# A change to a kernel

A Trainium2 kernel in raw Bass. Each change is traced through the code before it is run; then its result is given, and at the end why.

## The inputs

The reference program's inputs, by name, type and shape:

~~~text
L0_attn_x: float32 [4, 2048, 256]
L0_attn_norm_w: float32 [256]
L0_attn_norm_b: float32 [256]
L0_attn_in_proj_w: float32 [1024, 256]
L0_attn_conv_w_f: float32 [512, 1, 4]
L0_attn_conv_b_f: float32 [512]
L0_attn_x_proj_w_f: float32 [48, 512]
L0_attn_dt_proj_w_f: float32 [512, 16]
L0_attn_dt_proj_b_f: float32 [512]
L0_attn_A_log_f: float32 [512, 16]
L0_attn_D_f: float32 [512]
L0_attn_conv_w_r: float32 [512, 1, 4]
L0_attn_conv_b_r: float32 [512]
L0_attn_x_proj_w_r: float32 [48, 512]
L0_attn_dt_proj_w_r: float32 [512, 16]
L0_attn_dt_proj_b_r: float32 [512]
L0_attn_A_log_r: float32 [512, 16]
L0_attn_D_r: float32 [512]
L0_attn_out_proj_w: float32 [256, 512]
L0_ffn_attn_norm_w: float32 [256]
L0_ffn_ffn_norm_w: float32 [256]
L0_ffn_wq: float32 [256, 256]
L0_ffn_wk: float32 [64, 256]
L0_ffn_wv: float32 [64, 256]
L0_ffn_wo: float32 [256, 256]
L0_ffn_gate_w: float32 [8, 256]
L0_ffn_expert_w: float32 [8, 256, 256]
~~~

## The kernel

This version passes the check below. Parts that the changes do not touch are left out, as marked.

~~~python
import concourse.bass as bass
from concourse import mybir
from contextlib import ExitStack
F32 = mybir.dt.float32
BF16 = mybir.dt.bfloat16
ALU = mybir.AluOpType
ACT = mybir.ActivationFunctionType
AX = mybir.AxisListType
P = 128
C = 256
CK = C // P
CH = 512
# ... lines 13 to 17 left out
DI, DS, DTR = 512, 16, 16
DM = DI // P
TAPS = 4
HALO = TAPS - 1
WIN = CH + 2 * HALO
UNITS = DM * DS
class Phase:
# ... lines 25 to 28 left out
    def sb(self, name, shape, dtype=F32):
        return self.ctx.enter_context(self.nc.sbuf_tensor(f"{self.tag}_{name}", shape, dtype))
    def sem(self, name):
        self.sems.append(self.nc.alloc_semaphore(f"{self.tag}_{name}"))
        return self.sems[-1]
# ... lines 34 to 44 left out
def hold(eng, sem, value, passed):
    eng.wait_ge(sem, value)
    eng.sem_inc(passed, 1)
def rows(ap, i):
    return ap[bass.ds(i * CH, CH), :].rearrange("(t p) c -> p t c", p=P)
def cols(ap, i):
    return ap[:, bass.ds(i * CH, CH)].rearrange("(m p) t -> p m t", p=P)
def make_constants(nc, ident):
    with Phase(nc, "const") as ph:
        made = ph.sem("made")
# ... lines 55 to 63 left out
    NC = S // CH
# ... lines 65 to 67 left out
        sb, sem = ph.sb, ph.sem
        xs = sb("xs", [P, TT, C])
        tn = sb("tn", [P, TT, C])
        an = sb("an", [P, TT, C])
# ... lines 72 to 88 left out
        dve_passed, sp_passed = sem("dve_passed"), sem("sp_passed")
        t_ready, t_stored, a_ready = sem("t_ready"), sem("t_stored"), sem("a_ready")
        aT_ps, aT_sb, q_ps, k_ps, v_ps = sem("aT_ps"), sem("aT_sb"), sem("q_ps"), sem("k_ps"), sem("v_ps")
        high, rest, mid, low, v_ready = sem("high"), sem("rest"), sem("mid"), sem("low"), sem("v_ready")
        stored = sem("stored")
# ... lines 94 to 151 left out
                def split(i):
                    dve.wait_ge(q_ps, i + 1)
                    dve.wait_ge(high, 2 * i + 1)
                    nc.vector.tensor_tensor(qr[:, :, :], psum[:, 2:4, :], q3[:, 0, :, :], ALU.subtract).then_inc(rest, 1)
                    dve.wait_ge(high, 2 * i + 2)
                    nc.vector.tensor_tensor(kr[:, :], psum[0:KW, 4, :], k3[:, 0, :], ALU.subtract).then_inc(rest, 1)
                    dve.wait_ge(stored, STORES * i)
                    dve.wait_ge(mid, 2 * i + 1)
                    nc.vector.tensor_tensor(q3[:, 2, :, :], qr[:, :, :], q3[:, 1, :, :], ALU.subtract).then_inc(low, 1)
                    dve.wait_ge(mid, 2 * i + 2)
                    nc.vector.tensor_tensor(k3[:, 2, :], kr[:, :], k3[:, 1, :], ALU.subtract).then_inc(low, 1)
# ... lines 163 to 229 left out
def attention(nc, tag, psum, ident, qp, kp, v_in, ao, B, S):
    NT_Q = S // P
    NQB = S // CH
    N = B * KVH
    MROWS = REP * NT_Q
    NBUF = 3
# ... lines 236 to 244 left out
    NP = len(pieces)
    PB = 4
# ... lines 247 to 258 left out
    before = [0]
# ... lines 260 to 277 left out
    place = {use: n for n, use in enumerate(uses)}
# ... lines 279 to 292 left out
    with Phase(nc, tag) as ph:
        sb, sem = ph.sb, ph.sem
# ... lines 295 to 297 left out
        E = sb("e", [P, PB, REP, CH])
# ... lines 299 to 307 left out
        made, loaded = sem("made"), [sem(f"loaded{p}") for p in range(NBUF)]
        m_ps, m_red, n_max, mT_ps = sem("m_ps"), sem("m_red"), sem("n_max"), sem("mT_ps")
        m_high, m_rest, m_mid, m_low, m_in = sem("m_high"), sem("m_rest"), sem("m_mid"), sem("m_low"), sem("m_in")
        sp_passed, pool_passed, pe_passed = sem("sp_passed"), sem("pool_passed"), sem("pe_passed")
        s_ps, e_ready, masked, pv = sem("s_ps"), sem("e_ready"), sem("masked"), sem("pv")
        o_sb, oT_ps, recip, normed, stored = sem("o_sb"), sem("oT_ps"), sem("recip"), sem("normed"), sem("stored")
        BANK_O = 4
# ... lines 315 to 324 left out
                def load(it, par):
                    q, k, v = Q[par], K[par], V[par]
                    row = 0
                    for n in (3, 2, 1):
                        src = qp[bass.ds(it * REP, REP), 0:n, :, :]
                        sp.dma_start(q[row:row + n * HD, :, :], src.rearrange("h p d t -> (p d) h t")).then_inc(loaded[par], 16)
                        for r in range(n):
                            sp.dma_start(k[row + r * HD:row + (r + 1) * HD, :],
                                         kp[bass.ds(it, 1), 3 - n, :, :].rearrange("o d t -> (o d) t")).then_inc(loaded[par], 16)
                        row += n * HD
                    sp.dma_start(v[:, :, 0:HD], v_in[bass.ds(it, 1), :, :].rearrange("o (n p) d -> p (o n) d", p=P)
                                 ).then_inc(loaded[par], 16)
# ... lines 337 to 340 left out
                def store(it, qb):
                    b, g = it // KVH, it % KVH
                    sp.wait_ge(normed, it * NQB + qb + 1)
                    sp.dma_start(ao[bass.ds(b * S + qb * CH, CH), bass.ds(g * REP * HD, REP * HD)]
                                 .rearrange("(t p) c -> p t c", p=P),
                                 on[:, :, :, :].rearrange("p t h d -> p t (h d)")).then_inc(stored, 16)
# ... lines 347 to 547 left out
                def split(it):
                    dve.wait_ge(m_high, it + 1)
                    nc.vector.tensor_tensor(mr[:, :], psum[0:MROWS, turn_bank(("max", 0)), 0:P], m3[:, 0, :], ALU.subtract).then_inc(m_rest, 1)
                    dve.wait_ge(m_mid, it + 1)
                    nc.vector.tensor_tensor(m3[:, 2, :], mr[:, :], m3[:, 1, :], ALU.subtract).then_inc(m_low, 1)
# ... lines 553 to 581 left out
def ffn_out(nc, tag, psum, ident, ao, t_in, x, x_out, w_norm, woT, gateT, expT, n_chunks):
    NP = NE // 2
    GATE = 13
    ADDED0 = 6
    with Phase(nc, tag) as ph:
        sb, sem = ph.sb, ph.sem
# ... lines 588 to 598 left out
        lg, ex, sel = (sb(n, [P, TT, NE]) for n in ("lg", "ex", "sel"))
# ... lines 600 to 609 left out
        w_in, ones, masks, sp_passed = sem("w_in"), sem("ones"), sem("masks"), sem("sp_passed")
# ... lines 611 to 615 left out
        e_ps, added, r_ready, stored = sem("e_ps"), sem("added"), sem("r_ready"), sem("stored")
        BANK_A, BANK_O, BANK_L, BANKS_E = 0, 2, 2, (4, 5, 6, 7)
# ... lines 618 to 627 left out
                def load(i, par, first=False):
                    if not first:
                        hold(sp, aT_ps, i, sp_passed)
                        hold(sp, h_ready, 2 * i, sp_passed)
                    sp.dma_start(aos[:, :, :], rows(ao, i)).then_inc(at_in, 16)
                    sp.dma_start(ts[:, :, :], rows(t_in, i)).then_inc(at_in, 16)
                    if not first:
                        sp.wait_ge(r_ready, TT * (i - 1))
                    sp.dma_start(xs[par][:, :, :], rows(x, i)).then_inc(x_in[par], 16)
# ... lines 637 to 817 left out
def mamba_in(nc, tag, psum, ident, x, base, xp, zs, w_norm, b_norm, inT, B, S):
    NC = S // CH
    n_chunks = B * NC
    with Phase(nc, tag) as ph:
        sb, sem = ph.sb, ph.sem
        xs = sb("xs", [P, TT, C])
        sn = sb("sn", [P, TT, C])
        an = sb("an", [P, TT, C])
        bs = sb("bs", [P, TT, C])
# ... lines 827 to 836 left out
        dve_passed, sp_passed = sem("dve_passed"), sem("sp_passed")
        s_ready, a_ready, b_ready, b_stored = sem("s_ready"), sem("a_ready"), sem("b_ready"), sem("b_stored")
        aT_ps, aT_sb, x_ps, z_ps = sem("aT_ps"), sem("aT_sb"), sem("x_ps"), sem("z_ps")
        x_ready, z_ready, stored, zeroed = sem("x_ready"), sem("z_ready"), sem("stored"), sem("zeroed")
        with nc.Block() as block:
# ... lines 842 to 867 left out
            def _(dve):
                nc.vector.memset(zero[:, :, :], 0.0).then_inc(zeroed, 1)
                def norm(i):
# ... lines 871 to 891 left out
                    for t in range(TT):
                        dve.wait_ge(s_ready, TT * i + t + 1)
                        nc.vector.tensor_scalar(an[:, t, :], sn[:, t, :], rs[:, 1, t:t + 1], None,
                                                ALU.mult).then_inc(a_ready, 1)
                    dve.wait_ge(b_stored, 16 * i)
                    nc.vector.tensor_tensor(bs[:, :, :], xs[:, :, :], sn[:, :, :], ALU.add).then_inc(b_ready, 1)
                norm(0)
                def chunk(i, last):
                    if not last:
                        norm(i + 1)
                    dve.wait_ge(stored, 32 * i)
# ... lines 903 to 907 left out
            def _(pe):
                pe.wait_ge(w_in, 48)
                def chunk(i, last):
                    pe.wait_ge(aT_sb, CK * i)
                    for t in range(TT):
                        pe.wait_ge(a_ready, TT * i + t + 1)
                        for k in range(CK):
                            ins = nc.tensor.transpose(psum[:, k, t * P:(t + 1) * P], an[:, t, k * P:(k + 1) * P],
                                                      ident[:, :])
                    ins.then_inc(aT_ps, 1)
                    pe.wait_ge(aT_sb, CK * (i + 1))
                    for m in range(DM):
                        for half, bank, read, made in ((0, 2, x_ready, x_ps), (1, 4, z_ready, z_ps)):
                            if not (isinstance(i, int) and i == 0 and m < 2):
# ... lines 922 to 926 left out
                            ins.then_inc(made, 1)
# ... lines 928 to 934 left out
            def _(act):
# ... lines 936 to 940 left out
                def chunk(i, last):
                    act.wait_ge(aT_ps, i + 1)
                    act.wait_ge(z_ps, DM * i)
                    for k in range(CK):
                        nc.scalar.activation(aT[:, k, :], psum[:, k, :], ACT.Identity, scale=wn[:, k:k + 1],
                                             bias=bn[:, k:k + 1]).then_inc(aT_sb, 1)
                    if not last:
                        root(i + 1)
                    act.wait_ge(stored, 32 * i)
                    for m in range(DM):
                        act.wait_ge(z_ps, DM * i + m + 1)
                        nc.scalar.activation(zo[:, m, :], psum[:, 4 + m % 2, :], ACT.Silu).then_inc(z_ready, 1)
                root(0)
                looped(act, n_chunks, chunk)
def mamba_scan(nc, tag, psum, ident, reverse, xp, zs, y_other, y_out, conv_w, conv_b, xprojT, dtT, dt_b, a_log, d_w, B, S):
# ... lines 956 to 979 stand in the diff
        u = [sb(f"u{p}", [P, DM, CH]) for p in range(2)]
        dt = [sb(f"dt{p}", [P, DM, CH]) for p in range(2)]
        du = [sb(f"du{p}", [P, DM, CH]) for p in range(2)]
# ... lines 983 to 996 stand in the diff
        if reverse:
            yi = sb("yi", [P, DM, CH])
        cw, cb, tb, dw = sb("cw", [P, DM, TAPS]), sb("cb", [P, DM]), sb("tb", [P, DM]), sb("dw", [P, DM])
        cwd = sb("cwd", [P, DM, TAPS, P])
        dwd = sb("dwd", [P, DM, P])
# ... lines 1002 to 1022 stand in the diff
            if B > 1:
# ... lines 1024 to 1029 stand in the diff
                def load(i):
                    at = place(i)
                    sp.dma_start(win[:, :, :], xp[:, bass.ds(at // NC, 1), bass.ds((at % NC) * CH, WIN)]
                                 .rearrange("(m p) o t -> p m (o t)", p=P)).then_inc(win_in, 16)
# ... lines 1034 to 1062 stand in the diff
            def _(pool):
# ... lines 1064 to 1092 stand in the diff
            def _(pe):
# ... lines 1094 to 1182 stand in the diff
            def _(act):
                act.wait_ge(w_in, 112)
# ... lines 1185 to 1235 stand in the diff
                split(0, 0)
                middle(0, 0)
                for m in range(DM):
# ... lines 1239 to 1302 stand in the diff
                        ins = nc.vector.tensor_scalar(cwd[:, m, j, :], ident[:, :], cw[:, m, j:j + 1], None, ALU.mult)
                ins.then_inc(diags, 1)
                for m in range(DM):
                    ins = nc.vector.tensor_scalar(dwd[:, m, :], ident[:, :], dw[:, m:m + 1], None, ALU.mult)
# ... lines 1307 to 1370 stand in the diff
        ys = [sb(f"ys{p}", [P, DM, CH]) for p in range(2)]
        bs = [sb(f"bs{p}", [P, TT, C]) for p in range(2)]
        res = sb("res", [P, TT, C])
        wo = sb("wo", [P, DM, C])
        w_in, loaded = sem("w_in"), [sem("loaded_even"), sem("loaded_odd")]
        o_ps, added, stored = sem("o_ps"), sem("added"), sem("stored")
# ... lines 1377 to 1380 left out
        with nc.Block() as block:
            @block.sync
            def _(sp):
                def load(i, par, at):
                    sp.dma_start(ys[par][:, :, :], cols(y_in, at)).then_inc(loaded[par], 16)
                    sp.dma_start(bs[par][:, :, :], rows(base, at)).then_inc(loaded[par], 16)
                load(0, 0, 0)
                load(1, 1, 1)
                sp.dma_start(wo[:, :, :], outT.rearrange("(m p) n -> p m n", p=P)).then_inc(w_in, 16)
                def step(i, par):
                    sp.wait_ge(added, 2 * (i + 1))
                    sp.dma_start(rows(x_out, i), res[:, :, :]).then_inc(stored, 16)
                    load(i + 2, par, (i + 2) % n_chunks)
                phase_steps(sp, step)
                sp.wait_ge(stored, 16 * n_chunks)
# ... lines 1396 to 1411 left out
            def _(dve):
                def step(i, par):
                    dve.wait_ge(stored, 16 * i)
                    dve.wait_ge(loaded[par], 32 * (i // 2 + 1))
                    for n in range(2):
                        dve.wait_ge(o_ps, 2 * i + n + 1)
                        nc.vector.tensor_tensor(res[:, 2 * n:2 * n + 2, :],
                                                psum[:, 2 * par + n, :].rearrange("p (t c) -> p t c", t=2),
                                                bs[par][:, 2 * n:2 * n + 2, :], ALU.add).then_inc(added, 1)
                phase_steps(dve, step)
def macaron_block(nc, x, out, f, m, B, S):
    NT, N = B * S, B * S // CH
    scratch = lambda name, shape, dtype=F32: nc.dram_tensor(name, shape, dtype, kind="Internal").ap()
# ... lines 1425 to 1430 left out
    base = scratch("base", (NT, C))
    xp = scratch("xp", (DI, B, S + 2 * HALO))
    zs, y, yz = (scratch(n, (DI, NT)) for n in ("zs", "y", "yz"))
    with ExitStack() as ctx:
        psum = ctx.enter_context(nc.psum_tensor("psum", [P, 8, CH], F32))
        ident = ctx.enter_context(nc.sbuf_tensor("ident", [P, P], F32))
# ... lines 1437 to 1443 left out
        for tag, reverse, other, to in (("f", False, None, y), ("r", True, y, yz)):
# ... lines 1445 to 1448 left out
def kernel(**inputs):
# ... lines 1450 to 1453 left out
    B, S, _ = a["L0_attn_x"].shape
# ... lines 1455 to 1457 left out
    data = {"x": np.ascontiguousarray(a["L0_attn_x"].reshape(B * S, C))}
# ... lines 1459 to 1472 left out
    for part, arrays in (("", data), ("f_", ffn), ("m_", mamba)):
        aps[part] = {k: nc.dram_tensor(f"in_{part}{k}", w.shape, mybir.dt.from_np(w.dtype), kind="ExternalInput").ap()
# ... lines 1475 to 1480 left out
~~~

## The check

Each version is built for the chip and then run in the instruction-level simulator with its race detector on. The run must end, and the outputs must be finite and agree with the reference within bounds. A version can fail by a data race, a semaphore race, a deadlock, NaN or inf, wrong values, a read of memory that it has not written, or a refusal by the build. The simulator fills memory that was never written with NaN and refuses most reads of bytes that still belong to an earlier tile.

## Change 1, to the kernel above

~~~diff
--- before.py
+++ after.py
@@ -956,24 +956,24 @@
     NC = S // CH
     N = B * NC
     BC = 2 * DS
-    SEG = CH + 1
-    NH, CB = 4, 4
-    POOL_N = ()
-    assert NC % 2 == 0 and DS % NH == DS % CB == 0 and len(POOL_N) % 2 == 0 and all(n >= 3 for n in POOL_N)
+    UNIT = [(n, m) for n in range(DS) for m in range(DM)]
+    NH, NCS = 4, 8
+    POOL_N = (3, 6, 9, 12, 15)
     DVE_N = [n for n in range(DS) if n not in POOL_N]
-    data = slice(0, CH) if reverse else slice(1, SEG)
-    SEED = CH if reverse else 0
-    LAST = 0 if reverse else CH
+    assert NC % 2 == 0 and DS % NH == DS % NCS == 0 and all(n >= 3 for n in POOL_N)
+    LAST = 0 if reverse else CH - 1
     flip = slice(None, None, -1) if reverse else slice(None)
-    X0 = 4
-    row_bank = lambda n: 6 + n % 2
-    TAP_SLOTS, S_SILU, S_X, S_DT, S_EXP, S_DU = 7, 8, 9, 10, 12, 13
-    tap_slot = [z * TAP_SLOTS // (TAPS * DM) for z in range(TAPS * DM)]
-    def db_place(n):
-        return 2 if n in POOL_N else DVE_N.index(n) % 2
+    BANK_A, BANK_B, BANK_X = 4, 6, 7
+    PE_DT, PE_CONV, PE_X = 2, 7, 14
+    A_SPLIT, A_MID, A_SOFT, A_EXP, A_LN, A_CONV, A_SILU = 0, 1, 4, 9, 10, 9, 13
+    V_REST, V_LOW = 0, 1
+    G_ADD, G_DU = 10, 11
     def b_count(i, n):
         made = POOL_N if n in POOL_N else DVE_N
         return len(made) * i + sum(z <= n for z in made)
+    def b_turn(par, n):
+        made = POOL_N if n in POOL_N else DVE_N
+        return (par * (len(made) % 2) + made.index(n)) % 2
     with Phase(nc, tag) as ph:
         sb, sem = ph.sb, ph.sem
         win = sb("win", [P, DM, WIN])
@@ -983,14 +983,13 @@
         sp1 = sb("sp1", [P, DM, CH])
         bc = [sb(f"bc{p}", [3 * BC, CH], BF16) for p in range(2)]
         mid0 = sb("mid0", [BC, CH], BF16)
-        rest = sb("rest", [BC, CH])
         xd = sb("xd", [BC + DTR, CH])
-        sel = sb("sel", [3 * BC, BC, P], BF16)
-        db = [sb(f"db{p}", [P, DM, SEG]) for p in range(3 if POOL_N else 2)]
-        dec = [sb(f"dec{p}", [P, DM, SEG]) for p in range(2)]
-        h = [sb(f"h{p}", [P, DM, SEG]) for p in range(NH)]
-        cs = sb("cs", [P, CB, CH])
-        bs = sb("bs", [P, CH]) if POOL_N else None
+        sel = sb("sel", [3 * BC, DS, P], BF16)
+        db = [sb(f"db{p}", [P, DM, CH]) for p in range(2)]
+        dbp = sb("dbp", [P, DM, CH])
+        h = [sb(f"h{p}", [P, DM, CH]) for p in range(NH)]
+        cs = sb("cs", [P, NCS, CH])
+        bs = [sb(f"bs{p}", [P, CH]) for p in range(2)]
         state = sb("state", [P, DS, DM])
         zeros = sb("zeros", [P, DM])
         yo = sb("yo", [P, DM, CH])
@@ -1002,21 +1001,21 @@
         al, an = sb("al", [P, DM, DS]), sb("an", [P, DM, DS])
         wx = sb("wx", [P, DM, BC + DTR])
         wt = sb("wt", [BC + DTR, DI])
+        bcd = [nc.dram_tensor(f"{tag}_bcd{p}", (BC, CH), F32, kind="Internal").ap() for p in range(2)]
         sp_passed = sem("sp_passed")
         w_in, made, a_exp, a_neg, diags = sem("w_in"), sem("made"), sem("a_exp"), sem("a_neg"), sem("diags")
         cleared, win_in, cv_ps, cv_sb, u_ready = sem("cleared"), sem("win_in"), sem("cv_ps"), sem("cv_sb"), sem("u_ready")
         xp_ps, xd_sb, bc_high, bc_rest, bc_mid, bc_low = (sem(n) for n in ("xp_ps", "xd_sb", "bc_high", "bc_rest", "bc_mid", "bc_low"))
-        mid0_sb = sem("mid0_sb")
+        bc_out, c_in, b_in = sem("bc_out"), sem("c_in"), [sem("b_in_even"), sem("b_in_odd")]
         dt_ps, dt_read, logs, dt_ready, du_ready = sem("dt_ps"), sem("dt_read"), sem("logs"), sem("dt_ready"), sem("du_ready")
-        b_ps, c_ps, b_sb, c_sb, decay = sem("b_ps"), sem("c_ps"), sem("b_sb"), sem("c_sb"), sem("decay")
-        dve_b, pool_b, seeded = sem("dve_b"), sem("pool_b"), sem("seeded")
+        b_ps, decay = sem("b_ps"), sem("decay")
+        dve_b, pool_b = sem("dve_b"), sem("pool_b")
         scanned, carried, hc_ready, summed = sem("scanned"), sem("carried"), sem("hc_ready"), sem("summed")
         y_done, y_read, stored = sem("y_done"), sem("y_read"), sem("stored")
         y_in, z_in, y_added = sem("y_in"), sem("z_in"), sem("y_added")
-        CLEARED = 2 + 2
-        HC0 = CB
+        NP = len(POOL_N)
         def place(i):
-            return (2 * N - 1 - i) % N if reverse else i % N
+            return (4 * N - 1 - i) % N if reverse else i % N
         def in_steps(eng, step):
             for r in range(NC):
                 step(r, r % 2, r == 0, r == 0, r == NC - 1)
@@ -1024,6 +1023,8 @@
                 with eng.Fori(0, B - 1) as b:
                     for r in range(NC):
                         step(b * NC + NC + r, r % 2, False, r == 0, r == NC - 1)
+        def chunk_of(i, par, n):
+            return (i, par, n) if n < DS else (i + 1, 1 - par, n - DS)
         with nc.Block() as block:
             @block.sync
             def _(sp):
@@ -1034,29 +1035,58 @@
                 def store(i):
                     hold(sp, y_read, DM * (i + 1), sp_passed)
                     sp.dma_start(cols(y_out, place(i)), yo[:, :, :]).then_inc(stored, 16)
-                def load_z(i):
-                    sp.dma_start(yo[:, :, :], cols(zs, place(i))).then_inc(z_in, 16)
+                def store_bc(i, par):
+                    hold(sp, xd_sb, i + 1, sp_passed)
+                    sp.dma_start(bcd[par], xd[0:BC, :]).then_inc(bc_out, 16)
+                def row_c(i, par, n):
+                    if n == 0:
+                        hold(sp, bc_out, 16 * (i + 1), sp_passed)
+                    sp.dma_start(cs[:, n % NCS, :], bcd[par][DS + n:DS + n + 1, :].to_broadcast([P, CH])).then_inc(c_in, 16)
+                def row_b(i, par, j):
+                    sp.dma_start(bs[(par * (NP % 2) + j) % 2][:, :], bcd[par][POOL_N[j]:POOL_N[j] + 1, :].to_broadcast([P, CH])
+                                 ).then_inc(b_in[(par * (NP % 2) + j) % 2], 16)
                 load(0)
                 for dst, src in ((cw[:, :, :], conv_w), (cb[:, :], conv_b), (tb[:, :], dt_b), (dw[:, :], d_w), (al[:, :, :], a_log),
                                  (wx[:, :, :], xprojT.rearrange("(m p) n -> p m n", p=P)), (wt[BC:BC + DTR, :], dtT)):
                     sp.dma_start(dst, src).then_inc(w_in, 16)
                 if reverse:
                     sp.dma_start(yi[:, :, :], cols(y_other, place(0))).then_inc(y_in, 16)
+                sp.wait_ge(cv_ps, DM)
+                load(1)
+                store_bc(0, 0)
+                for n in range(NCS):
+                    row_c(0, 0, n)
+                for j in range(2):
+                    row_b(0, 0, j)
                 def step(i, par, first, opens, ends):
-                    hold(sp, cv_ps, DM * (i + 1), sp_passed)
-                    load(i + 1)
-                    if not first:
-                        store(i - 1)
-                    if reverse:
-                        if not first:
-                            hold(sp, stored, 16 * i, sp_passed)
-                        load_z(i)
-                        hold(sp, y_added, DM * (i + 1), sp_passed)
-                        sp.dma_start(yi[:, :, :], cols(y_other, place(i + 1))).then_inc(y_in, 16)
+                    for n in range(DS):
+                        if n == 0:
+                            hold(sp, cv_ps, DM * (i + 2), sp_passed)
+                            load(i + 2)
+                        if n == 1:
+                            store_bc(i + 1, 1 - par)
+                        if n == 3 and not first:
+                            store(i - 1)
+                        if n == 5 and reverse:
+                            if not first:
+                                hold(sp, stored, 16 * i, sp_passed)
+                            sp.dma_start(yo[:, :, :], cols(zs, place(i))).then_inc(z_in, 16)
+                            hold(sp, y_added, DM * (i + 1), sp_passed)
+                            sp.dma_start(yi[:, :, :], cols(y_other, place(i + 1))).then_inc(y_in, 16)
+                        hold(sp, hc_ready, DS * i + n + 1, sp_passed)
+                        row_c(*chunk_of(i, par, n + NCS))
+                        if n in POOL_N:
+                            hold(sp, pool_b, b_count(i, n), sp_passed)
+                            j = POOL_N.index(n) + 2
+                            row_b(*((i, par, j) if j < NP else (i + 1, 1 - par, j - NP)))
                 in_steps(sp, step)
                 store(N - 1)
                 sp.wait_ge(stored, 16 * N)
-                sp.wait_ge(win_in, 16 * (N + 1))
+                sp.wait_ge(win_in, 16 * (N + 2))
+                sp.wait_ge(bc_out, 16 * (N + 1))
+                sp.wait_ge(c_in, 16 * (DS * N + NCS))
+                for p in range(2):
+                    sp.wait_ge(b_in[p], 16 * len(range(p, NP * N + 2, 2)))
                 if reverse:
                     sp.wait_ge(y_in, 16 * (N + 1))
             @block.gpsimd
@@ -1064,29 +1094,34 @@
                 pool.wait_ge(made, 1)
                 for part in range(3):
                     nc.gpsimd.affine_select(out=sel[:, :, :], in_=sel[:, :, :], compare_op=ALU.not_equal, fill=1.0,
-                                            base=-part * BC, pattern=[[-1, BC], [0, P]], channel_multiplier=1).then_inc(made, 1)
+                                            base=-part * BC, pattern=[[-1, DS], [0, P]], channel_multiplier=1).then_inc(made, 1)
                     pool.wait_ge(made, part + 2)
-                pool.sem_inc(hc_ready, HC0)
+                def softplus(i, par):
+                    pool.wait_ge(logs, 2 * (i + 1))
+                    nc.gpsimd.tensor_tensor(dt[par][:, :, :], sp1[:, :, :], dt[par][:, :, :], ALU.add).then_inc(dt_ready, 1)
                 def times_u(i, par):
                     pool.wait_ge(dt_ready, i + 1)
                     pool.wait_ge(u_ready, i + 1)
                     nc.gpsimd.tensor_tensor(du[par][:, :, :], dt[par][:, :, :], u[par][:, :, :], ALU.mult).then_inc(du_ready, 1)
                 def times_b(i, par, n):
-                    pool.wait_ge(b_sb, b_count(i, n))
-                    pool.wait_ge(scanned, DS * i + n - 3)
-                    nc.gpsimd.tensor_tensor(db[2][:, :, data], du[par][:, :, :], bs[:, :].unsqueeze(1).to_broadcast([P, DM, CH]),
+                    turn, j = b_turn(par, n), POOL_N.index(n)
+                    pool.wait_ge(b_in[turn], 16 * ((NP * i + j) // 2 + 1))
+                    pool.wait_ge(du_ready, i + 1)
+                    nc.gpsimd.tensor_tensor(dbp[:, :, :], du[par][:, :, :], bs[turn][:, :].unsqueeze(1).to_broadcast([P, DM, CH]),
                                             ALU.mult).then_inc(pool_b, 1)
+                softplus(0, 0)
                 times_u(0, 0)
                 def step(i, par, first, opens, ends):
                     for n in range(DS):
                         pool.wait_ge(carried, DS * i + n + 1)
-                        pool.wait_ge(c_sb, DS * i + n + 1)
-                        hb = h[n % NH][:, :, data]
-                        nc.gpsimd.tensor_tensor(hb, hb, cs[:, n % CB, :].unsqueeze(1).to_broadcast([P, DM, CH]), ALU.mult
-                                                ).then_inc(hc_ready, 1)
+                        pool.wait_ge(c_in, 16 * (DS * i + n + 1))
+                        nc.gpsimd.tensor_tensor(h[n % NH][:, :, :], h[n % NH][:, :, :],
+                                                cs[:, n % NCS, :].unsqueeze(1).to_broadcast([P, DM, CH]), ALU.mult).then_inc(hc_ready, 1)
                         if n + 3 in POOL_N:
                             times_b(i, par, n + 3)
-                        if n == S_DU:
+                        if n == G_ADD:
+                            softplus(i + 1, 1 - par)
+                        if n == G_DU:
                             times_u(i + 1, 1 - par)
                 in_steps(pool, step)
             @block.tensor
@@ -1094,89 +1129,85 @@
                 pe.wait_ge(w_in, 112)
                 pe.wait_ge(made, 4)
                 pe.wait_ge(diags, 2)
-                def conv(i, par, z):
-                    m, j = z // TAPS, z % TAPS
-                    if z == 0:
+                def conv(i, m):
+                    if m == 0:
                         pe.wait_ge(win_in, 16 * (i + 1))
-                        pe.wait_ge(dt_read, 2 * DM * i)
-                    if j == 0 and m >= 2:
-                        pe.wait_ge(cv_sb, DM * i + m - 1)
-                    off = 2 * HALO - j if reverse else j
-                    ins = nc.tensor.matmul(psum[:, X0 + m % 2, :], cwd[:, m, j, :], win[:, m, off:off + CH],
-                                           start=j == 0, stop=j == TAPS - 1)
-                    if j == TAPS - 1:
-                        ins.then_inc(cv_ps, 1)
+                        pe.wait_ge(dt_read, 2 * DM * i if not isinstance(i, int) or i > 0 else 0)
+                    else:
+                        pe.wait_ge(cv_sb, DM * i + m)
+                    for j in range(TAPS):
+                        off = 2 * HALO - j if reverse else j
+                        ins = nc.tensor.matmul(psum[:, BANK_X, :], cwd[:, m, j, :], win[:, m, off:off + CH],
+                                               start=j == 0, stop=j == TAPS - 1)
+                    ins.then_inc(cv_ps, 1)
                 def x_proj(i, par):
                     pe.wait_ge(u_ready, i + 1)
                     for m in range(DM):
-                        ins = nc.tensor.matmul(psum[0:BC + DTR, X0, :], wx[:, m, :], u[par][:, m, :],
+                        ins = nc.tensor.matmul(psum[0:BC + DTR, BANK_X, :], wx[:, m, :], u[par][:, m, :],
                                                start=m == 0, stop=m == DM - 1)
                     ins.then_inc(xp_ps, 1)
                 def dt_proj(i, m):
-                    pe.wait_ge(xd_sb, i + 1)
-                    if m >= 2:
-                        pe.wait_ge(dt_read, 2 * (DM * i + m - 1))
-                    nc.tensor.matmul(psum[:, X0 + m % 2, :], wt[BC:BC + DTR, m * P:(m + 1) * P], xd[BC:BC + DTR, :],
+                    if m == 0:
+                        pe.wait_ge(bc_mid, 2 * (i + 1))
+                        pe.wait_ge(bc_low, i + 1)
+                    else:
+                        pe.wait_ge(dt_read, 2 * (DM * i + m))
+                    nc.tensor.matmul(psum[:, BANK_X, :], wt[BC:BC + DTR, m * P:(m + 1) * P], xd[BC:BC + DTR, :],
                                      start=True, stop=True, tile_position=(BC, 0)).then_inc(dt_ps, 1)
-                def row_c(i, par, n):
+                def row_b(i, par, n):
                     if n == 0:
                         pe.wait_ge(bc_high, i + 1)
-                        pe.wait_ge(bc_mid, i + 1)
+                        pe.wait_ge(bc_mid, 2 * (i + 1))
                         pe.wait_ge(bc_low, i + 1)
-                    nc.tensor.matmul(psum[:, row_bank(n), :], sel[:, DS + n, :], bc[par][:, :], start=True, stop=True).then_inc(c_ps, 1)
-                def row_b(i, par, n):
-                    pe.wait_ge(c_sb, DS * i + n + 1)
-                    nc.tensor.matmul(psum[:, row_bank(n), :], sel[:, n, :], bc[par][:, :], start=True, stop=True).then_inc(b_ps, 1)
-                def row_is_free(i, n):
-                    pe.wait_ge(b_sb if n in POOL_N else dve_b, b_count(i, n))
-                def skip(i, first):
+                    nc.tensor.matmul(psum[:, BANK_B, :], sel[:, n, :], bc[par][:, :], start=True, stop=True).then_inc(b_ps, 1)
+                def next_row_b(i, par, n):
+                    pe.wait_ge(dve_b, b_count(i, n))
+                    after = n + 1
+                    while after % DS in POOL_N:
+                        after += 1
+                    row_b(*chunk_of(i, par, after))
+                def skip(i, par, first):
                     for m in range(DM):
                         if not first:
                             pe.wait_ge(y_read, DM * (i - 1) + m + 1)
-                        nc.tensor.matmul(psum[:, m, :], dwd[:, m, :], u[i_par[0]][:, m, :], start=True, stop=False)
+                        nc.tensor.matmul(psum[:, m, :], dwd[:, m, :], u[par][:, m, :], start=True, stop=False)
                     if reverse:
                         pe.wait_ge(y_in, 16 * (i + 1))
                         for m in range(DM):
                             nc.tensor.matmul(psum[:, m, :], ident[:, :], yi[:, m, :], start=False, stop=False).then_inc(y_added, 1)
                 def sum_state(i, n):
-                    pe.wait_ge(hc_ready, HC0 + DS * i + n + 1)
+                    pe.wait_ge(hc_ready, DS * i + n + 1)
                     for m in range(DM):
-                        ins = nc.tensor.matmul(psum[:, m, :], ident[:, :], h[n % NH][:, m, data], start=False, stop=n == DS - 1)
+                        ins = nc.tensor.matmul(psum[:, m, :], ident[:, :], h[n % NH][:, m, :], start=False, stop=n == DS - 1)
                         if n == DS - 1:
                             ins.then_inc(y_done, 1)
                     pe.sem_inc(summed, 1)
-                i_par = [0]
-                for z in range(TAPS * DM):
-                    conv(0, 0, z)
+                for m in range(DM):
+                    conv(0, m)
                 x_proj(0, 0)
                 for m in range(DM):
                     dt_proj(0, m)
-                row_c(0, 0, 0)
                 row_b(0, 0, 0)
-                row_c(0, 0, 1)
-                row_b(0, 0, 1)
+                for m in range(DM):
+                    conv(1, m)
+                x_proj(1, 1)
+                next_row_b(0, 0, 0)
                 def step(i, par, first, opens, ends):
-                    i_par[0] = par
-                    def later(n):
-                        return (i, par, n) if n < DS else (i + 1, 1 - par, n - DS)
-                    def earlier(n):
-                        return (i, n) if n >= 0 else (i - 1, n + DS)
                     for n in range(DS):
-                        for z in range(TAPS * DM):
-                            if tap_slot[z] == n:
-                                conv(i + 1, 1 - par, z)
-                        if n == S_X:
-                            x_proj(i + 1, 1 - par)
-                        for m in range(DM):
-                            if n == S_DT + m // 2:
-                                dt_proj(i + 1, m)
-                        row_is_free(i, n)
-                        row_c(*later(n + 2))
-                        row_b(*later(n + 2))
+                        if (n + 1) % DS not in POOL_N:
+                            next_row_b(*chunk_of(i, par, n + 1))
                         if n == 1:
-                            skip(i, first)
-                        if n or not first:
-                            sum_state(*earlier(n - 1))
+                            skip(i, par, first)
+                        if n:
+                            sum_state(i, n - 1)
+                        elif not first:
+                            sum_state(i - 1, DS - 1)
+                        if PE_DT <= n < PE_DT + DM:
+                            dt_proj(i + 1, n - PE_DT)
+                        if PE_CONV <= n < PE_CONV + DM:
+                            conv(i + 2, n - PE_CONV)
+                        if n == PE_X:
+                            x_proj(i + 2, par)
                 in_steps(pe, step)
                 sum_state(N - 1, DS - 1)
             @block.scalar
@@ -1185,51 +1216,39 @@
                 nc.scalar.activation(an[:, :, :], al[:, :, :], ACT.Exp).then_inc(a_exp, 1)
                 def conv_out(i, par, m):
                     act.wait_ge(cv_ps, DM * i + m + 1)
-                    nc.scalar.activation(u[par][:, m, :], psum[:, X0 + m % 2, :], ACT.Identity, bias=cb[:, m:m + 1]).then_inc(cv_sb, 1)
+                    nc.scalar.activation(u[par][:, m, :], psum[:, BANK_X, :], ACT.Identity, bias=cb[:, m:m + 1]).then_inc(cv_sb, 1)
                 def silu(i, par):
                     act.wait_ge(cv_sb, DM * (i + 1))
                     nc.scalar.activation(u[par][:, :, :], u[par][:, :, :], ACT.Silu).then_inc(u_ready, 1)
                 def split(i, par):
                     act.wait_ge(xp_ps, i + 1)
-                    act.wait_ge(bc_rest, i)
-                    nc.scalar.activation(xd[:, :], psum[0:BC + DTR, X0, :], ACT.Copy).then_inc(xd_sb, 1)
-                    act.wait_ge(xd_sb, i + 1)
-                    nc.scalar.activation(bc[par][0:BC, :], xd[0:BC, :], ACT.Copy).then_inc(bc_high, 1)
+                    act.wait_ge(bc_out, 16 * i)
+                    nc.scalar.activation(xd[:, :], psum[0:BC + DTR, BANK_X, :], ACT.Copy).then_inc(xd_sb, 1)
+                    nc.scalar.activation(bc[par][0:BC, :], psum[0:BC, BANK_X, :], ACT.Copy).then_inc(bc_high, 1)
                 def middle(i, par):
                     act.wait_ge(bc_rest, i + 1)
-                    nc.scalar.activation(bc[par][BC:2 * BC, :], rest[:, :], ACT.Copy).then_inc(bc_mid, 1)
+                    nc.scalar.activation(mid0[:, :], psum[0:BC, BANK_X, :], ACT.Copy).then_inc(bc_mid, 1)
+                    nc.scalar.activation(bc[par][BC:2 * BC, :], psum[0:BC, BANK_X, :], ACT.Copy).then_inc(bc_mid, 1)
                 def softplus_in(i, par, m):
                     act.wait_ge(dt_ps, DM * i + m + 1)
                     if m == 0:
                         act.wait_ge(dt_ready, i)
-                    nc.scalar.activation(sp1[:, m, :], psum[:, X0 + m % 2, :], ACT.Abs, bias=tb[:, m:m + 1]).then_inc(dt_read, 1)
-                    nc.scalar.activation(dt[par][:, m, :], psum[:, X0 + m % 2, :], ACT.Relu, bias=tb[:, m:m + 1]).then_inc(dt_read, 1)
+                    nc.scalar.activation(sp1[:, m, :], psum[:, BANK_X, :], ACT.Abs, bias=tb[:, m:m + 1]).then_inc(dt_read, 1)
+                    nc.scalar.activation(dt[par][:, m, :], psum[:, BANK_X, :], ACT.Relu, bias=tb[:, m:m + 1]).then_inc(dt_read, 1)
                 def softplus_exp(i):
                     act.wait_ge(dt_read, 2 * DM * (i + 1))
                     nc.scalar.activation(sp1[:, :, :], sp1[:, :, :], ACT.Exp, scale=-1.0).then_inc(logs, 1)
                 def softplus_ln(i):
                     act.wait_ge(logs, 2 * i + 1)
                     nc.scalar.activation(sp1[:, :, :], sp1[:, :, :], ACT.Ln, bias=1.0).then_inc(logs, 1)
-                def copy_c(i, n):
-                    act.wait_ge(c_ps, DS * i + n + 1)
-                    act.wait_ge(hc_ready, HC0 + DS * i + n - CB + 1)
-                    nc.scalar.activation(cs[:, n % CB, :], psum[:, row_bank(n), :], ACT.Copy).then_inc(c_sb, 1)
-                def copy_b(i, n):
-                    act.wait_ge(b_ps, DS * i + n + 1)
-                    act.wait_ge(pool_b, b_count(i, n) - 1)
-                    nc.scalar.activation(bs[:, :], psum[:, row_bank(n), :], ACT.Copy).then_inc(b_sb, 1)
-                def decays(i, par, n):
-                    if n == 0:
-                        act.wait_ge(dt_ready, i + 1)
-                    for m in range(DM):
-                        ins = nc.scalar.activation(dec[n % 2][:, m, data], dt[par][:, m, :], ACT.Exp, scale=an[:, m, n:n + 1])
-                    ins.then_inc(decay, 1)
-                def seed(i, n):
-                    act.wait_ge(carried, DS * (i - 1) + n + 1)
-                    nc.scalar.activation(db[db_place(n)][:, :, SEED], state[:, n, :], ACT.Copy).then_inc(seeded, 1)
                 def carry(n, ends):
                     kept = zeros[:, :] if ends else h[n % NH][:, :, LAST]
                     nc.scalar.activation(state[:, n, :], kept, ACT.Copy).then_inc(carried, 1)
+                def read_y(i, m):
+                    act.wait_ge(y_done, DM * i + m + 1)
+                    if m == 0:
+                        act.wait_ge(stored, 16 * i)
+                    nc.scalar.activation(yo[:, m, :], psum[:, m, :], ACT.Copy).then_inc(y_read, 1)
                 for m in range(DM):
                     conv_out(0, 0, m)
                 silu(0, 0)
@@ -1239,64 +1258,51 @@
                     softplus_in(0, 0, m)
                 softplus_exp(0)
                 softplus_ln(0)
-                copy_c(0, 0)
-                copy_c(0, 1)
+                for m in range(DM):
+                    conv_out(1, 1, m)
+                silu(1, 1)
                 act.wait_ge(a_neg, 1)
-                act.wait_ge(cleared, CLEARED)
-                nc.scalar.activation(db[db_place(0)][:, :, SEED], state[:, 0, :], ACT.Copy).then_inc(seeded, 1)
-                decays(0, 0, 0)
+                act.wait_ge(cleared, 2)
                 def step(i, par, first, opens, ends):
-                    def later(n):
-                        return (i, par, n) if n < DS else (i + 1, 1 - par, n - DS)
-                    for n in range(DS):
-                        if n or not first:
-                            act.wait_ge(scanned, DS * i + n)
+                    for k, (n, m) in enumerate(UNIT):
+                        if k >= 2 or not first:
+                            act.wait_ge(scanned, UNITS * i + k - 1)
+                        if k == 0:
+                            act.wait_ge(dt_ready, i + 1)
+                        if m == 1 and (n or not first):
+                            act.wait_ge(scanned, UNITS * i + DM * n)
                             carry((n - 1) % DS, ends if n else opens)
-                        i1, par1, n1 = later(n + 1)
-                        if n + 1 < DS and first:
-                            nc.scalar.activation(db[db_place(n1)][:, :, SEED], state[:, n1, :], ACT.Copy).then_inc(seeded, 1)
-                        else:
-                            seed(i1, n1)
-                        decays(i1, par1, n1)
-                        i2, par2, n2 = later(n + 2)
-                        copy_c(i2, n2)
-                        if n2 in POOL_N:
-                            copy_b(i2, n2)
+                        nc.scalar.activation(psum[:, BANK_A + k % 2, :], dt[par][:, m, :], ACT.Exp, scale=an[:, m, n:n + 1]
+                                             ).then_inc(decay, 1)
                         if not reverse and n == 1 and not first:
-                            read_y(i - 1)
-                        for m in range(DM):
-                            if n == tap_slot[m * TAPS + TAPS - 1] + 1:
-                                conv_out(i + 1, 1 - par, m)
-                        if n == S_SILU:
-                            silu(i + 1, 1 - par)
-                        if n == S_X:
+                            read_y(i - 1, m)
+                        if m != 1:
+                            continue
+                        if n == A_SPLIT:
                             split(i + 1, 1 - par)
-                        if n == S_X + 1:
+                        if n == A_MID:
                             middle(i + 1, 1 - par)
-                        for m in range(DM):
-                            if n == S_DT + m // 2:
-                                softplus_in(i + 1, 1 - par, m)
-                        if n == S_EXP:
+                        if A_SOFT <= n < A_SOFT + DM:
+                            softplus_in(i + 1, 1 - par, n - A_SOFT)
+                        if n == A_EXP:
                             softplus_exp(i + 1)
+                        if n == A_LN:
                             softplus_ln(i + 1)
-                def read_y(i):
-                    for m in range(DM):
-                        act.wait_ge(y_done, DM * i + m + 1)
-                        if m == 0:
-                            act.wait_ge(stored, 16 * i)
-                        nc.scalar.activation(yo[:, m, :], psum[:, m, :], ACT.Copy).then_inc(y_read, 1)
+                        if A_CONV <= n < A_CONV + DM:
+                            conv_out(i + 2, par, n - A_CONV)
+                        if n == A_SILU:
+                            silu(i + 2, par)
                 in_steps(act, step)
-                act.wait_ge(scanned, DS * N)
+                act.wait_ge(scanned, UNITS * N)
                 carry(DS - 1, True)
                 if not reverse:
-                    read_y(N - 1)
+                    for m in range(DM):
+                        read_y(N - 1, m)
             @block.vector
             def _(dve):
                 nc.vector.memset(sel[:, :, :], 0.0).then_inc(made, 1)
                 nc.vector.memset(state[:, :, :], 0.0).then_inc(cleared, 1)
                 nc.vector.memset(zeros[:, :], 0.0).then_inc(cleared, 1)
-                for p in range(2):
-                    nc.vector.memset(dec[p][:, :, SEED], 0.0).then_inc(cleared, 1)
                 dve.wait_ge(w_in, 112)
                 for m in range(DM):
                     for j in range(TAPS):
@@ -1307,64 +1313,54 @@
                 ins.then_inc(diags, 1)
                 dve.wait_ge(a_exp, 1)
                 nc.vector.tensor_scalar(an[:, :, :], an[:, :, :], -1.0, None, ALU.mult).then_inc(a_neg, 1)
-                def split(i, par):
+                dve.wait_ge(cleared, 2)
+                def split_rest(i, par):
+                    dve.wait_ge(xd_sb, i + 1)
                     dve.wait_ge(bc_high, i + 1)
-                    dve.wait_ge(bc_mid, i)
-                    nc.vector.tensor_tensor(rest[:, :], xd[0:BC, :], bc[par][0:BC, :], ALU.subtract).then_inc(bc_rest, 1)
-                    dve.wait_ge(bc_rest, i + 1)
-                    nc.vector.tensor_copy(mid0[:, :], rest[:, :]).then_inc(mid0_sb, 1)
-                    dve.wait_ge(mid0_sb, i + 1)
-                    nc.vector.tensor_tensor(bc[par][2 * BC:3 * BC, :], rest[:, :], mid0[:, :], ALU.subtract).then_inc(bc_low, 1)
-                def softplus(i, par):
-                    dve.wait_ge(logs, 2 * (i + 1))
-                    nc.vector.tensor_tensor(dt[par][:, :, :], sp1[:, :, :], dt[par][:, :, :], ALU.add).then_inc(dt_ready, 1)
+                    nc.vector.tensor_tensor(psum[0:BC, BANK_X, :], psum[0:BC, BANK_X, :], bc[par][0:BC, :], ALU.subtract).then_inc(bc_rest, 1)
+                def split_low(i, par):
+                    dve.wait_ge(bc_mid, 2 * i + 1)
+                    nc.vector.tensor_tensor(bc[par][2 * BC:3 * BC, :], psum[0:BC, BANK_X, :], mid0[:, :], ALU.subtract).then_inc(bc_low, 1)
                 def times_b(i, par, n):
-                    if n in POOL_N:
-                        return
-                    dve.wait_ge(b_ps, DS * i + n + 1)
+                    dve.wait_ge(b_ps, b_count(i, n))
                     if n == 0:
                         dve.wait_ge(du_ready, i + 1)
-                    nc.vector.tensor_tensor(db[db_place(n)][:, :, data], du[par][:, :, :],
-                                            psum[:, row_bank(n), :].unsqueeze(1).to_broadcast([P, DM, CH]), ALU.mult).then_inc(dve_b, 1)
-                def read_y(i):
-                    dve.wait_ge(z_in, 16 * (i + 1))
-                    for m in range(DM):
-                        dve.wait_ge(y_done, DM * i + m + 1)
-                        nc.vector.tensor_tensor(yo[:, m, :], psum[:, m, :], yo[:, m, :], ALU.mult).then_inc(y_read, 1)
-                split(0, 0)
-                softplus(0, 0)
+                    nc.vector.tensor_tensor(db[b_turn(par, n)][:, :, :], du[par][:, :, :],
+                                            psum[:, BANK_B, :].unsqueeze(1).to_broadcast([P, DM, CH]), ALU.mult).then_inc(dve_b, 1)
+                def read_y(i, m):
+                    if m == 0:
+                        dve.wait_ge(z_in, 16 * (i + 1))
+                    dve.wait_ge(y_done, DM * i + m + 1)
+                    nc.vector.tensor_tensor(yo[:, m, :], psum[:, m, :], yo[:, m, :], ALU.mult).then_inc(y_read, 1)
+                split_rest(0, 0)
+                split_low(0, 0)
                 times_b(0, 0, 0)
                 def step(i, par, first, opens, ends):
-                    def later(n):
-                        return (i, par, n) if n < DS else (i + 1, 1 - par, n - DS)
-                    for n in range(DS):
-                        i1, par1, n1 = later(n + 1)
-                        if n:
-                            dve.wait_ge(scanned, DS * i + n)
-                        elif not first:
-                            dve.wait_ge(scanned, DS * i)
-                        times_b(i1, par1, n1)
+                    for k, (n, m) in enumerate(UNIT):
+                        if m == 0:
+                            if (n + 1) % DS not in POOL_N:
+                                if k or not first:
+                                    dve.wait_ge(scanned, UNITS * i + k)
+                                times_b(*chunk_of(i, par, n + 1))
+                            if not first:
+                                dve.wait_ge(carried, DS * (i - 1) + n + 1)
+                            if n >= NH or not first:
+                                dve.wait_ge(summed, DS * i + n - NH + 1)
+                            dve.wait_ge(pool_b if n in POOL_N else dve_b, b_count(i, n))
+                        made_b = dbp if n in POOL_N else db[b_turn(par, n)]
+                        dve.wait_ge(decay, UNITS * i + k + 1)
+                        nc.vector.tensor_tensor_scan(h[n % NH][:, m, flip], psum[:, BANK_A + k % 2, flip], made_b[:, m, flip],
+                                                     state[:, n, m:m + 1], ALU.mult, ALU.add).then_inc(scanned, 1)
                         if reverse and n == 1 and not first:
-                            read_y(i - 1)
-                        dve.wait_ge(decay, DS * i + n + 1)
-                        dve.wait_ge(seeded, DS * i + n + 1)
-                        if n in POOL_N:
-                            dve.wait_ge(pool_b, b_count(i, n))
-                        else:
-                            dve.wait_ge(dve_b, b_count(i, n))
-                        if n >= NH or not first:
-                            dve.wait_ge(summed, DS * i + n - NH + 1)
-                        nc.vector.tensor_tensor_scan(h[n % NH][:, :, :].rearrange("p m t -> p (m t)")[:, flip],
-                                                     dec[n % 2][:, :, :].rearrange("p m t -> p (m t)")[:, flip],
-                                                     db[db_place(n)][:, :, :].rearrange("p m t -> p (m t)")[:, flip],
-                                                     0.0, ALU.mult, ALU.add).then_inc(scanned, 1)
-                        if n == S_X:
-                            split(i + 1, 1 - par)
-                        if n == S_EXP:
-                            softplus(i + 1, 1 - par)
+                            read_y(i - 1, m)
+                        if m == 3 and n == V_REST:
+                            split_rest(i + 1, 1 - par)
+                        if m == 3 and n == V_LOW:
+                            split_low(i + 1, 1 - par)
                 in_steps(dve, step)
                 if reverse:
-                    read_y(N - 1)
+                    for m in range(DM):
+                        read_y(N - 1, m)
 def mamba_out(nc, tag, psum, y_in, base, x_out, outT, n_chunks):
     with Phase(nc, tag) as ph:
         sb, sem = ph.sb, ph.sem
~~~

### Trace

1. Hunks in order.
 - Constants: the SEG-padded layout goes. BANK_A=4 (4,5), BANK_B=6, BANK_X=7, POOL_N=(3,6,9,12,15), NCS=8, `b_turn`.
 - Buffers: `rest` and `dec` go; `dbp`, two `bs` and an 8-slot `cs` come; `sel` halves; DRAM `bcd` is new.
 - Semaphores: `bc_out`, `c_in`, `b_in[2]` come; `c_sb`, `b_sb`, `seeded`, `mid0_sb` go.
 - SP: stores B/C rows to `bcd` and broadcasts them back by DMA.
 - Pool: `softplus`, `times_b` into `dbp`.
 - PE: conv, x_proj and dt_proj on bank 7; rows of B on bank 6.
 - ACT: decays into banks 4/5, hi/mid copies from bank 7, `read_y` per m.
 - DVE: in-place residual in bank 7, 64 scans per chunk seeded from `state`.

2. Space, reverse phase, bytes per partition: win 8288; u, dt, du 49152; sp1 8192; bc, mid0, xd 5120; sel 4096; db, dbp 24576; h 32768; cs 16384; bs 4096; yo, yi 16384; cwd, dwd 10240; the rest about 4200 with ident. The sum is near 183500, far below about 208 KiB.

3. Operand legality. The scan takes `psum[:, BANK_A + k % 2, flip]` and `made_b[:, m, flip]`: one PSUM tensor input, one SBUF. The initial value is a [P,1] operand. `split_rest` reads bank 7 and SBUF and writes fp32 to PSUM; `split_low` reads bank 7 and `mid0`, both on partitions 0-31. GpSimd touches only SBUF. All are allowed.

4. Is a decay bank overwritten too early? ACT at k waits `scanned >= UNITS*i + k - 1`. At k=2 that is 1, so unit 0 has left bank 4. At k=0 of chunk 1 it is 63, so unit 62 is done. At k=63 it is 62, so unit 61 is done. Closed.

5. B rows on bank 6. The prelude writes row 0, then `next_row_b(0,0,0)` waits `dve_b >= 1` and writes row 1. In step 0, n=0 waits 2 and writes row 2; n=1 waits 3, skips 3 and writes row 4; n=2 does nothing; n=3 waits 4 and writes row 5. At n=13, row 14 being read leads past 15 to row 0 of the next chunk. Eleven DVE rows per chunk match `b_count`.

6. `dbp` and `bs`. The Pool writes `dbp` for n+3 after `carried` has reached n+1, which follows the scans of n. Row j of B has global number 5i+j; its turn is that parity and its wait is `16*((NP*i+j)//2+1)`. `row_b` for j+2 is issued only after `pool_b` for j, so each `b_in` has one DMA in flight. That pair is sound.

7. Can the engines deadlock? PE at n=3 waits for softplus_in m=0, made by ACT at n=4,m=1 after scanned 16, that is, units of n=0..3. Those scans need B rows issued by n=1 and no newer sum. At n=5 PE waits for ACT at n=6,m=1, needing units through n=5; row 5 was issued at n=3, and the sum of n=1 at n=2. Conv m=3 at n=10 needs ACT n=11 and scans through n=10; row 10 came at n=7. x_proj at n=14 needs silu at ACT n=13. No cycle appears. The first-step SP hold on `cv_ps >= 8` is met by the prelude's conv(1).

8. Reuse of `xd` and `u`. `split(1)` waits `bc_out >= 16`, so the store of xd(0) is done, and softplus_in(0) has already required dt_proj(0). `conv_out(2)` writes u[0] at n=9; its convs follow skip(0) at n=1 on PE, and times_u(0) is done. Closed.

9. Bank 7 during the B/C split. `middle` runs two ACT copies from `psum[0:BC, BANK_X]`, each raising `bc_mid`. `split_low` waits only `bc_mid >= 2*i + 1`, after the first. DVE then reads bank 7, quadrant 0, while ACT's second copy reads the same. The Trainium skill's PSUM page says that two engines on one bank and quadrant collide, reads against reads included. No bytes change during these reads, so data ordering itself holds. Whether the simulator's detector counts two reads is not shown. This stays a real hazard on the chip and an uncertain one in the check.

10. The C rows. The prelude runs `for n in range(NCS): row_c(0, 0, n)`. Only n=0 has a hold (`bc_out`); the eight DMAs then go out back to back, each `.then_inc(c_in, 16)`. What separates them? Nothing: no wait stands between them.

11. The Pool's first wait is `pool.wait_ge(c_in, 16 * (DS*i+n+1))` = 16 at i=0, n=0. In flight are increments worth 128. The Trainium skill's DMA page explains that a DMA's 16 is posted in parts by up to 16 independent engines, that DMAs on one issuing engine do not complete in order, and that a wait on a semaphore shared by in-flight DMAs can be filled by a later DMA's parts. So 16 can consist of parts from rows 0, 1 and 2 while slot `cs[:, 0, :]` is incomplete.

12. Does a later line repair it? In steady state SP holds `hc_ready >= DS*i+n+1`, then issues row n+8. Later rows may still be in flight at a wait: at i=0, n=3 the Pool waits for 64 while rows 8 to 10 can be outstanding. Later, at i=1, n=0, the wait is 272, again with later rows outstanding. The last totals, `16*(DS*N+NCS)`, match, but only as a final drain. At the Pool's first product nothing else orders the `cs` write with the Pool's read.

13. Comparison inside the code: `b_in` is split by parity, and `loaded` in mamba_out is split likewise, for two DMAs in flight; `w_in` is awaited at its full total of 112. `c_in` alone has intermediate waits with many DMAs outstanding.

14. DRAM `bcd`: `store_bc(i+1)` at n=1 overwrites the buffer of chunk i-1, whose rows SP held to `hc_ready` through n=15 and whose B rows to `pool_b`. This is ordered.

15. Weighing. The prefetch on one semaphore is structural: from the first Pool product, the wait for 16 can be met by different DMAs' increments. It should be reported as a semaphore race; the unsynchronised read of `cs` is its consequence. The bank 7 overlap in step 9 comes earlier in time, but involves only reads, so it ranks second. Deadlock and space checks closed. The forecast is a failure by semaphore race on `c_in`.

Verdict before the run: it fails with a semaphore race (chance of passing: 12 in 100).

### Result

The version failed with a data race.

~~~text
PsumBankConflict: PSUM bank conflict (core 0): DVE READ(psum) and the earlier Activation READ(psum) both use PSUM bank 7, partitions 0-31, and nothing orders them: the earlier instruction is Activation instruction #1788 and engine DVE is only synchronized with Activation instructions through #1787.
Prior Instruction I-17180 : ACT Activation out=[dt.bfloat16@scan_f_bc0_set+16384:[[512, 32], [1, 512]]] in=[dt.float32@psum_set+3584:[[4096, 32], [1, 512]], 0, 1, 0] func=ActivationFunctionType.Copy  update:S[scan_f_bc_mid]++1
Current Instruction I-19518 : DVE TensorTensor wait:S[scan_f_bc_mid]>=1 out=[dt.bfloat16@scan_f_bc0_set+32768:[[512, 32], [1, 512]]] in=[dt.float32@psum_set+3584:[[4096, 32], [1, 512]], dt.bfloat16@scan_f_mid0_set:[[512, 32], [1, 512]]] op=AluOpType.subtract  update:S[scan_f_bc_low]++1
~~~

## Trying a fix

Step 9 found this: Activation #1788 is the second `middle` copy; DVE's `split_low`, synchronized through #1787, waits `scan_f_bc_mid` for 1. It must wait for 2, `2 * (i + 1)`. The separate `c_in` fault of steps 10 to 12 needs one semaphore per `cs` slot.

~~~diff
--- before.py
+++ after.py
@@ -1007,5 +1007,5 @@
         cleared, win_in, cv_ps, cv_sb, u_ready = sem("cleared"), sem("win_in"), sem("cv_ps"), sem("cv_sb"), sem("u_ready")
         xp_ps, xd_sb, bc_high, bc_rest, bc_mid, bc_low = (sem(n) for n in ("xp_ps", "xd_sb", "bc_high", "bc_rest", "bc_mid", "bc_low"))
-        bc_out, c_in, b_in = sem("bc_out"), sem("c_in"), [sem("b_in_even"), sem("b_in_odd")]
+        bc_out, c_in, b_in = sem("bc_out"), [sem(f"c_in{p}") for p in range(NCS)], [sem("b_in_even"), sem("b_in_odd")]
         dt_ps, dt_read, logs, dt_ready, du_ready = sem("dt_ps"), sem("dt_read"), sem("logs"), sem("dt_ready"), sem("du_ready")
         b_ps, decay = sem("b_ps"), sem("decay")
@@ -1042,5 +1042,5 @@
                     if n == 0:
                         hold(sp, bc_out, 16 * (i + 1), sp_passed)
-                    sp.dma_start(cs[:, n % NCS, :], bcd[par][DS + n:DS + n + 1, :].to_broadcast([P, CH])).then_inc(c_in, 16)
+                    sp.dma_start(cs[:, n % NCS, :], bcd[par][DS + n:DS + n + 1, :].to_broadcast([P, CH])).then_inc(c_in[n % NCS], 16)
                 def row_b(i, par, j):
                     sp.dma_start(bs[(par * (NP % 2) + j) % 2][:, :], bcd[par][POOL_N[j]:POOL_N[j] + 1, :].to_broadcast([P, CH])
@@ -1085,5 +1085,6 @@
                 sp.wait_ge(win_in, 16 * (N + 2))
                 sp.wait_ge(bc_out, 16 * (N + 1))
-                sp.wait_ge(c_in, 16 * (DS * N + NCS))
+                for p in range(NCS):
+                    sp.wait_ge(c_in[p], 16 * (DS // NCS * N + 1))
                 for p in range(2):
                     sp.wait_ge(b_in[p], 16 * len(range(p, NP * N + 2, 2)))
@@ -1115,5 +1116,5 @@
                     for n in range(DS):
                         pool.wait_ge(carried, DS * i + n + 1)
-                        pool.wait_ge(c_in, 16 * (DS * i + n + 1))
+                        pool.wait_ge(c_in[n % NCS], 16 * (DS // NCS * i + n // NCS + 1))
                         nc.gpsimd.tensor_tensor(h[n % NH][:, :, :], h[n % NH][:, :, :],
                                                 cs[:, n % NCS, :].unsqueeze(1).to_broadcast([P, DM, CH]), ALU.mult).then_inc(hc_ready, 1)
@@ -1320,5 +1321,5 @@
                     nc.vector.tensor_tensor(psum[0:BC, BANK_X, :], psum[0:BC, BANK_X, :], bc[par][0:BC, :], ALU.subtract).then_inc(bc_rest, 1)
                 def split_low(i, par):
-                    dve.wait_ge(bc_mid, 2 * i + 1)
+                    dve.wait_ge(bc_mid, 2 * (i + 1))
                     nc.vector.tensor_tensor(bc[par][2 * BC:3 * BC, :], psum[0:BC, BANK_X, :], mid0[:, :], ALU.subtract).then_inc(bc_low, 1)
                 def times_b(i, par, n):
~~~

Both ACT reads of bank 7 now precede the DVE read, and ACT needs nothing from `split_low` before its second copy. Each `c_in` slot has one DMA in flight, because SP holds `hc_ready` before reuse, and receives `2 * N + 1` DMAs. The patch adds seven semaphores. The main risk is another fault in this large change that the early stop hid, in the loop or the reverse phase. Chance of passing: 77 in 100.

The patched version passed the check.

The run confirms the longer wait; the check passes, on no chip. The wait is a real order and cures the bank conflict; it gives up only the overlap of `split_low` with ACT's second copy. The `c_in` hunks keep the eight-row prefetch at the price of seven more semaphores. No run tested them alone, so that they cure a fault which the check would report is not proven.

## Why change 1 failed

The deciding rule is on the PSUM page of the Trainium skill: two engines may not use one bank and quadrant at once, reads against reads included. The earlier kernel kept the residual in the SBUF buffer `rest`, so its `middle` and `split` shared no PSUM bank in these reads.

By that page a chip would be harmed when the two streams overlap: `PSUM_COLLISION`, status 1004, and mostly wrong data for the readers. On a chip this is not run.

The trace in hindsight. Step 9 found the exact pair and the short wait, then demoted it: "No bytes change during these reads, so data ordering itself holds" and "an uncertain one in the check". The page cited in that step includes reads against reads, and the result shows that the detector counts them too and that the check files the bank conflict as a data race. Step 15 repeated the error: it granted that the pair "comes earlier in time" and still ranked it second, so its forecast named a semaphore race on `c_in` where the check reported the bank conflict.

Steps 10 to 13 on `c_in` agree with the DMA page's warning against intermediate waits on one semaphore with several DMAs in flight. An increment of the prefetched rows 1 to 7, which the first wait for 16 did not count, is ordered neither after that wait nor after the increments counted, so it races with that wait. The message does not concern `c_in`, and no run shows that fault alone. The patched version does not have it: a slot's next DMA is issued only after the Pool has used the slot. Step 13 miscounts `loaded` in `mamba_out`: each `load` issues two DMAs on its parity's semaphore, so four can be in flight, and the wait for `32 * (i // 2 + 1)` asks for both of its own. The counts of steps 2, 4, 5 and 7 hold when redone.

To carry over. When an SBUF intermediate is moved into PSUM and two engines then read it, check that every access by one engine is awaited before the other's, reads included. Where several instructions raise one semaphore, compare the awaited count with the last that touches the bank.
